# A change to a kernel

A Trainium2 kernel in raw Bass. Each change is traced through the code before it is run; then its result is given, and at the end why.

## The inputs

From the reference program:

~~~python
kernel_name = 'mk_seq_preln_d2_jaxref_r8_e4fa82'
~~~

The reference program's inputs, by name, type and shape:

~~~text
L0_attn_x: float32 [2, 1024, 256]
L0_attn_norm_w: float32 [256]
L0_attn_norm_b: float32 [256]
L0_attn_x_proj_w: float32 [256, 256]
L0_attn_dt_proj_w: float32 [256, 128]
L0_attn_dt_proj_b: float32 [256]
L0_attn_A_log: float32 [256, 64]
L0_attn_D_param: float32 [256]
L0_attn_out_proj_w: float32 [256, 256]
L0_ffn_Wg: float32 [256, 8]
L0_ffn_w1: float32 [8, 256, 1024]
L0_ffn_w2: float32 [8, 1024, 256]
L1_attn_Wq: float32 [256, 256]
L1_attn_bq: float32 [256]
L1_attn_Wk: float32 [256, 256]
L1_attn_bk: float32 [256]
L1_attn_Wv: float32 [256, 256]
L1_attn_bv: float32 [256]
L1_attn_Wo: float32 [256, 256]
L1_attn_bo: float32 [256]
L1_ffn_w_gate: float32 [1024, 256]
L1_ffn_w_up: float32 [1024, 256]
L1_ffn_w_down: float32 [256, 1024]
~~~

## The kernel

This version passes the check below. Parts that the changes do not touch are left out, as marked.

~~~python
from contextlib import ExitStack
from math import gcd
import numpy as np
import concourse.bass as bass
from concourse import mybir
P = 128
F32 = mybir.dt.float32
BF16 = mybir.dt.bfloat16
U32 = mybir.dt.uint32
ALU = mybir.AluOpType
ACT = mybir.ActivationFunctionType
AX = mybir.AxisListType
BATCH, SEQ, D = 2, 1024, 256
TOK = BATCH * SEQ
TILES = TOK // P
DH = D // P
RANK, STATE, CSPAN = 128, 64, 64
EXPERTS, FF = 8, 1024
CAP = -(-5 * TOK * 2 // (4 * EXPERTS))
SLOTS = EXPERTS * CAP
# ... lines 21 to 26 stand in the diff
        self.q, self.met = q, {}
    def wait_ge(self, sem, value):
        if value > self.met.get(id(sem), 0):
            self.q.wait_ge(sem, value)
            self.met[id(sem)] = value
class Tally:
    def __init__(self, sem):
        self.sem, self.n = sem, 0
    def up(self, by=1):
        self.n += by
        return by
class Kit:
    def __init__(self, nc, ctx):
        self.nc, self.ctx, self.named = nc, ctx, {}
        self.pe, self.act, self.dve = Queue(nc.tensor), Queue(nc.scalar), Queue(nc.vector)
        self.pool, self.sp = Queue(nc.gpsimd), Queue(nc.sync)
# ... lines 43 to 46 left out
        self.dve_own = Tally(self.sem("dve_own"))
        self.act_own = Tally(self.sem("act_own"))
    def sem(self, name):
        if name not in self.named:
            self.named[name] = self.ctx.enter_context(self.nc.semaphore("s_" + name))
        return self.named[name]
    def sb(self, name, shape, dt=F32, ctx=None):
        return (ctx or self.ctx).enter_context(self.nc.sbuf_tensor(name, shape, dt))
    def dram(self, name, shape, dt=F32):
        return self.nc.dram_tensor(name, shape, dt).ap()
class BankTable:
    def __init__(self, k, banks, keys):
        self.of, count = {}, k.products
        for u, key in enumerate(keys):
# ... lines 61 to 66 left out
    def bank(self, key):
        return self.banks[self.of[key][0]]
# ... lines 69 to 71 left out
    def is_evac(self, key):
        b, n = self.of[key]
        return self.evac[b], n + 1
# ... lines 75 to 79 left out
    def evacs(self, key):
        return self.evac[self.of[key][0]], 1
T = 64
CHUNKS = TOK // T
CPB = SEQ // T
G = 16
GROUPS = P // G
ROWG = 4
RCH = P // ROWG
LAG = 2
S = 8
# ... lines 91 to 95 left out
def build(nc, a, out):
    with ExitStack() as ctx:
        k = Kit(nc, ctx)
        sem = k.sem
        s = dict(parts_d=k.dram("parts_d", [NP, DH, P, TOK], BF16),
# ... lines 101 to 108 stand in the diff
        s |= dict(zip(("norm_w", "norm_b", "skip_w", "dt_b", "bq"), (cols[:, i, :] for i in range(5))))
        s["cols"] = cols
        k.pool.q.memset(s["eps"][:, :], EPS)
        k.pool.q.memset(s["one"][:, :], 1.0).then_inc(sem("ones"), 1)
# ... lines 113 to 119 stand in the diff
            selective_scan(k, a, s)
            nc.all_engine_barrier()
        rest(k, a, out, s)
PREPARE = (("moments", (0,)), ("scale", 0), ("turn", 0), ("moments", (1, 2, 3)), ("project", 0), ("scale", 1), ("softplus", 0),
           ("sum", 0), ("turn", 1), ("split", 0), ("project", 1), ("scale", 2), ("softplus", 1),
# ... lines 125 to 127 left out
    for step, blk in PREPARE:
# ... lines 129 to 137 left out
def load_rows(k, s, c):
# ... lines 139 to 142 left out
    for at in range(S):
        k.sp.q.dma_start(s["xdiag"][NP * DH * at:NP * DH * (at + 1), buf, :, at // 2].rearrange("r b d e -> r b (d e)"),
                         x_src[at]).then_inc(ld, 16)
    for dh in range(DH):
        k.sp.q.dma_start(s["bstat"][dh:ROWS:DH, buf, :, STATE * dh:STATE * (dh + 1)], b_src).then_inc(ld, 16)
    for g in range(ROWG):
        src = s["parts_d"][:, :, RCH * g:RCH * (g + 1), t].rearrange("k h p t -> (k h) p t")
        k.sp.q.dma_start(s["rows"][32 * g:32 * g + NP * DH, buf, :, :], src).then_inc(ld, 16)
# ... lines 151 to 155 left out
def prepare(k, a, s):
    pe, act, dve, pool, sp, sem = k.pe, k.act, k.dve, k.pool, k.sp, k.sem
    ident = s["ident"]
    with ExitStack() as ctx:
        sb = lambda name, shape, dt=F32: k.sb(name, shape, dt, ctx)
# ... lines 161 to 166 left out
        for n in range(2):
            dt_parts.append(sb(f"dt_parts{n}", [P, 3, DH, 512], BF16))
            x_parts.append(sb(f"x_parts{n}", [P, 3, 8 * D + 2], BF16))
            if n == 0:
# ... lines 171 to 176 left out
                mom = sb("mom", [P, TILES, 2])
                var = sb("var", [P, TILES])
        b_parts = sb("b_parts", [P, 4, 4, 3, STATE], BF16)
        x1 = sb("x1n", [P, TILES // 2, D])
# ... lines 181 to 185 left out
        rstd = sb("rstd", [P, 2, TILES])
        x_in = a["x"].rearrange("b (i p) d -> p (b i) d", p=P)
        table = BankTable(k, 8, prepare_products())
        tiles_of = lambda blk: range(4 * blk, 4 * blk + 4)
# ... lines 190 to 197 left out
        def on_sp():
# ... lines 199 to 203 left out
            for step, blk in PREPARE:
# ... lines 205 to 208 left out
                elif step == "split":
                    st = sem(f"parts_st{blk % 2}")
# ... lines 211 to 234 left out
        def on_pool():
            for n in range(2):
                ins = pool.q.memset(x_parts[n][:, :, :].bitcast(F32), 0.0)
            ins.then_inc(sem("words_zero"), 1)
            pool.q.memset(s["bstat"][:, :, :, :].bitcast(F32), 0.0)
            pool.q.memset(s["rows"][:, :, :, :].bitcast(F32), 0.0).then_inc(sem("diag_zero"), 1)
            pool.q.memset(s["zero"][:, :], 0.0)
            pool.q.memset(s["cstat"][:, :, :], 0.0).then_inc(sem("zeroed"), 1)
            pool.q.memset(s["xdiag"][:, 1].bitcast(F32), 0.0).then_inc(sem("xdiag_zero1"), 1)
            pool.wait_ge(sem("a_lo"), 1)
            for j in range(3):
                pool.q.dma_start(s["decay_parts_d"][j].rearrange("h p n -> p h n"), a_parts[:, j, :, :]
                                 ).then_inc(sem("a_parts_st"), 16)
            pool.wait_ge(sem("xh"), 1)
            pool.q.memset(s["astat"][:, :, :].bitcast(F32), 0.0).then_inc(sem("astat_zero"), 1)
            pool.wait_ge(sem("a_parts_st"), 48)
            pool.wait_ge(sem("astat_zero"), 1)
            for g in range(ROWG):
                for dh in range(DH):
                    for j, (first, n) in enumerate(((0, 3), (6, 2), (10, 1))):
                        row = 32 * g + first + dh
                        pool.q.dma_start(
                            s["astat"][row:row + 2 * n - 1:2, RCH * g:RCH * (g + 1), dh * STATE:(dh + 1) * STATE],
                            s["decay_parts_d"][j:j + 1, dh, RCH * g:RCH * (g + 1), :].broadcast_to([n, RCH, STATE])
                        ).then_inc(sem("astat_ld"), 16)
            for blk in range(4):
                x_dst = s["x_parts_d"][t5_of(blk)].rearrange("(u p i) m d e -> u p i m (d e)", u=2, i=2)
                for j, made in enumerate(("hi", "mid", "lo")):
                    for u in range(2):
                        if blk == 3 and j == 2:
                            continue
                        pool.wait_ge(sem("x_" + made), 2 * blk + u + 1)
                        for m, (moving, _) in enumerate(INPUT_PAIRS):
                            if moving == j:
                                pool.q.dma_start(x_dst[u, :, :, m, :], x_words(blk, u, j)
                                                 ).then_inc(sem(f"x_st{blk % 2}"), 16)
        def on_act():
            own = k.act_own
# ... lines 273 to 288 left out
                act.q.activation(sd[:, 0, t], mom[:, t, 1], ACT.Sqrt, bias=s["eps"][:, 0:1]).then_inc(sem("p_sd"), 1)
                act.wait_ge(sem("p_var"), n + 1)
                act.q.activation(sd[:, 1, t], var[:, t], ACT.Sqrt, bias=s["eps"][:, 0:1]).then_inc(sem("p_sd"), 1)
            def turn(blk):
                if blk >= 2:
                    act.wait_ge(sem("dtx"), blk - 1)
                for dh in range(DH):
                    key = ("xn", blk, dh)
                    act.wait_ge(*table.is_full(key))
                    act.q.activation(xn_t[:, blk % 2, dh, :], table.bank(key)[:, :], ACT.Identity, bias=s["norm_b"][:, dh:dh + 1],
                                     scale=s["norm_w"][:, dh:dh + 1]).then_inc(*table.evacs(key))
# ... lines 300 to 357 left out
        def on_dve():
            own = k.dve_own
# ... lines 360 to 392 left out
            def scale(blk):
# ... lines 394 to 396 left out
                for once, made in ((True, "x1n"), (False, "xh")):
                    for i in tiles_of(blk):
                        dst = x1[:, i % (TILES // 2), :] if once else xa[:, i, :]
# ... lines 400 to 540 left out
NR = 4
HS = 5
ZEROS = 4
CT = P // T
# ... lines 545 to 565 left out
def scan_schedule():
# ... lines 567 to 599 left out
    for gi in range(TOTAL + GROUPS + LAG + len(TILE_END)):
# ... lines 601 to 614 left out
        c_read, step = divmod(gi - LAG, GROUPS)
# ... lines 616 to 618 left out
        for at, what in TILE_END:
            ended, rest = divmod(gi - LAG - GROUPS - len(Y_STEPS) - at, GROUPS * CT)
            if rest == GROUPS * (CT - 1) and 0 <= ended < TILES:
                yield from finish(ended, what)
        if j == 0 and 1 <= c < CHUNKS - 1:
            yield ("load_parts", c + 1)
        if gi == GROUPS + 2:
# ... lines 626 to 632 stand in the diff
    while routing:
# ... lines 634 to 644 stand in the diff
        tri_f, tri = sb("r_tri_f", [P, 2, P]), sb("r_tri", [P, 2, P], BF16)
        decay = sb("decay", [P, NB, G, T])
# ... lines 647 to 651 left out
        y_sb = sb("y_sb", [P, 2, P])
        y_t = sb("y_t", [P, DH, P])
# ... lines 654 to 659 stand in the diff
        top_i = sb("r_top_i", e3, U32)
        top_f = sb("r_top_f", [P, NR, 2])
        red_ = sb("r_red", [P, 3, NR])
        ones = sb("r_ones", [P, NR])
        before = sb("r_before", [P, EXPERTS])
        rows, xdiag, bstat, x_flat = s["rows"], s["xdiag"], s["bstat"], a["x"].rearrange("b s d -> (b s) d")
# ... lines 666 to 671 left out
        n_carried = lambda gi: gi + 1 - GROUPS * (gi // (GROUPS * CPB) + 1)
        half_slot = lambda c, half: (2 * c + half) % HS
        first_d = lambda j, half: 64 * (j // 4) + 32 * half + 8 * (j % 4)
# ... lines 675 to 681 stand in the diff
            def load_epilogue(i):
# ... lines 683 to 690 left out
            for kind, *x in schedule:
                if kind == "load_parts":
                    c = x[0]
                    sp.wait_ge(sem("inputs"), GROUPS * (c - 1))
# ... lines 695 to 700 left out
                elif kind == "resid":
                    c = x[0]
                    sp.wait_ge(sem("z_free"), x1_at[c])
                    sp.q.dma_start(s["x1_d"][c * P:(c + 1) * P, :], x1o[:, c % NR, :]).then_inc(sem(f"x1_st{c % NR}"), 16)
                elif kind == "load_epilogue":
                    load_epilogue(x[0])
                elif kind == "load_weights":
# ... lines 708 to 719 stand in the diff
                        for w, name in zip(expert_weights(s["shared"]), ("w1", "w2")):
                            sp.q.dma_start(w[:, e], a[name][e]).then_inc(sem(f"w_expert{e}"), 16)
            for i in range(NR):
                sp.wait_ge(sem(f"x1_st{i}"), 16 * (TILES // NR))
        def on_pe():
# ... lines 725 to 736 left out
            def stream(gi):
# ... lines 738 to 746 left out
                for half in range(2):
                    d = slice(first_d(j, half), first_d(j, half) + 8)
                    for b in range(BLKS):
                        to = per_d(bank_in[gi % 2])[:, 8 * half:8 * half + 8, S * b:S * (b + 1)]
# ... lines 751 to 753 left out
            def y(c, js):
                if js[0] == 0:
                    pe.wait_ge(sem("scan"), GROUPS * (c + 1))
# ... lines 757 to 780 left out
            for kind, *x in schedule:
# ... lines 782 to 803 left out
                elif kind == "tr":
# ... lines 805 to 811 stand in the diff
                    ins.then_inc(sem("r_xT"), 1)
# ... lines 813 to 830 left out
        def on_act():
# ... lines 832 to 857 left out
            sds, exps, tiles, firsts = Tally(sem("r_mom")), Tally(sem("r_sub")), Tally(sem("r_xT")), Tally(sem("first"))
            for kind, *x in schedule:
# ... lines 860 to 875 left out
                elif kind == "y_out":
# ... lines 877 to 880 left out
                    for th in range(CT):
                        for half in range(2):
                            at = half_slot(CT * i + th, half) > half_slot(CT * i + th, 1 - half)
# ... lines 884 to 910 left out
        def on_dve():
            own = k.dve_own
# ... lines 913 to 917 left out
            def scan(gi):
# ... lines 919 to 934 left out
                dve.q.tensor_tensor_scan(
                    out=h[:, half_slot(c, half), ch:ch + G, :].rearrange("p d t -> p (d t)"),
                    data0=decay[:, gi % NB, :, :].rearrange("p d t -> p (d t)"), data1=bank_in[gi % 2],
                    initial=0.0, op0=ALU.mult, op1=ALU.add).then_inc(sem("scan"), 1)
            def done(ins):
                ins.then_inc(own.sem, own.up())
# ... lines 941 to 943 left out
            for kind, *x in schedule:
# ... lines 945 to 950 left out
                if kind == "resid":
# ... lines 952 to 954 left out
                    if c >= NR:
                        dve.wait_ge(sem(f"x1_st{c % NR}"), 16 * (c // NR))
# ... lines 957 to 964 left out
                blk, args = x[0], x[1:]
                first, n = ROUTED[blk]
                at, n3, b3 = first % NR, n * EXPERTS, [P, n, EXPERTS]
                logit, prob, place, kept, tmp, cum, cs, top = (
                    v[:, 0:n, :] for v in (logit_, prob_, place_, kept_, tmp_, cum_, cs_, top_))
                hots = (oh0_[:, 0:n, :], oh1_[:, 0:n, :])
                red, ind, tiles = red_[:, :, 0:n], ind_[:, 0:n, :], slice(first, first + n)
# ... lines 972 to 983 left out
                elif kind == "rstd":
                    sds.up()
                    dve.wait_ge(sds.sem, sds.n)
                    done(dve.q.reciprocal(rstd[:, 0:n], sd[:, 0:n]))
                elif kind == "norm":
                    settle()
                    dve.wait_ge(sem("r_mom"), blk + 1)
# ... lines 991 to 999 stand in the diff
                    dve.wait_ge(logits.sem, logits.n)
                    dve.q.tensor_copy(logit[:, args[0], :], bank_z[:, 256:256 + EXPERTS]).then_inc(sem("z_free"), 1)
                    z_logit = args[1] + 1
# ... lines 1003 to 1020 left out
                elif kind == "top":
# ... lines 1022 to 1024 left out
                    done(ins)
                elif kind == "index":
                    settle()
                    for i in range(n):
                        ins = dve.q.max_index(top_i[:, i, :], top[:, i, :], prob[:, i, :])
# ... lines 1030 to 1035 stand in the diff
                    for j in range(2):
                        ins = dve.q.tensor_tensor(hots[j], per_expert(erow[:, 0, :]), per_tile(top_f[:, 0:n, j]), ALU.is_equal)
                    done(ins)
                elif kind == "ind":
                    settle()
                    dve.q.tensor_tensor(ind[:, :, :], hots[0], hots[1], ALU.add).then_inc(sem("r_ind"), 1)
                elif kind == "place":
# ... lines 1043 to 1045 left out
                    dve.q.tensor_copy(flat(place), bank_z[:, 256:256 + n3]).then_inc(sem("z_free"), 1)
# ... lines 1047 to 1066 left out
                elif kind in ("pick", "keep"):
                    settle()
                    done(dve.q.tensor_tensor(tmp[:, :, :], hots[args[0]], place[:, :, :] if kind == "pick" else kept[:, :, :],
                                             ALU.mult))
                elif kind in ("where", "keeps"):
                    settle()
# ... lines 1073 to 1079 stand in the diff
                    settle()
                    dve.q.tensor_scalar(slots[:, args[0], tiles], red[:, 2, :], float(SLOTS), None, ALU.add
                                        ).then_inc(sem("r_slot"), 1)
        def on_pool():
            wait_prepared(k, pool)
            pool.q.memset(ones[:, :], 1.0)
            pool.q.memset(before[:, :], 0.0)
            for kind, *x in schedule:
# ... lines 1088 to 1094 stand in the diff
                    pool.wait_ge(sem("exp"), 2 * gi + 2)
                    if c % CPB:
                        n, whole = n_carried(gi), carry[:, gi % NB, :]
                        half, ch = divmod(G * j, P // 2)
                        pool.wait_ge(sem("scan"), gi - GROUPS + 1)
                        if n > NB:
                            pool.wait_ge(sem("handed_on"), n - NB)
                        pool.q.tensor_tensor(whole, first, h[:, half_slot(c - 1, half), ch:ch + G, T - 1], ALU.mult
                                             ).then_inc(sem("carry_made"), 1)
                        pool.wait_ge(sem("z_free"), u0_at[c])
                        pool.wait_ge(sem("carry_made"), 2 * n - 1)
                        d = 64 * half + 8 * (j % 4)
                        own = u0[:, c % 2, d:d + 64].rearrange("p (h i) -> p h i", h=2)[:, :, 0:8]
                        pool.q.tensor_tensor(whole.rearrange("p (h i) -> p h i", h=2), whole.rearrange("p (h i) -> p h i", h=2), own,
                                             ALU.add).then_inc(sem("carry_made"), 1)
                        pool.wait_ge(sem("carry_made"), 2 * n)
                    pool.q.memset(first, 0.0).then_inc(sem("carried"), 1)
# ... lines 1112 to 1118 stand in the diff
                        in_=xl[:, first % NR + i, :], in_offset=None, bounds_check=SLOTS - 1, oob_is_err=False
                    ).then_inc(sem("scattered"), 16)
            pool.wait_ge(sem("scattered"), 32 * TILES)
        on_sp()
        on_act()
        on_pe()
        on_dve()
        on_pool()
def expert_weights(shared):
    half = P * P // 4
# ... lines 1129 to 1138 stand in the diff
    half_cap = CAP // 2
    ident = s["ident"]
    t_keys = lambda e: [("t", e, dh, first, n) for dh in range(DH) for first, n in ((0, 4), (4, 1))]
    u_keys = lambda e: [("u", e, f, c) for f in range(FT) for c in range(2)]
    d_keys = lambda e: [("d", e, st) for st in range(ST)]
# ... lines 1144 to 1146 left out
    table = BankTable(k, 8, order)
    on_act = {key for u, key in enumerate(order) if u % 2 == 0}
# ... lines 1149 to 1153 left out
    def on_pe():
        def transposes(e):
            pe.wait_ge(sem(f"xd_ld{e % 2}"), 16 * (e // 2 + 1))
# ... lines 1157 to 1163 left out
        def up(e):
            weights_here(pe, e, "w1")
            for key in t_keys(e):
                pe.wait_ge(*table.is_evac(key))
            for key in u_keys(e):
                _, _, f, c = key
                pe.wait_ge(*table.is_free(key))
                for dh in range(DH):
                    ins = pe.q.matmul(table.bank(key)[:, 0:half_cap], w1[:, e % 2, dh, f * P:(f + 1) * P],
                                      xdt[:, e % 2, dh, c * half_cap:(c + 1) * half_cap], start=dh == 0, stop=dh == 1)
                ins.then_inc(*table.fulls(key))
        def down(e):
            weights_here(pe, e, "w2")
            for key in u_keys(e):
                pe.wait_ge(*table.is_evac(key))
            for key in d_keys(e):
                st = key[2]
# ... lines 1181 to 1200 left out
    def wait_room(q, key):
# ... lines 1202 to 1205 left out
            q.wait_ge(*table.is_full(("u", e - 2, FT - 1, 1)))
# ... lines 1207 to 1213 stand in the diff
                dst, n = place(key)
                wait_room(act, key)
# ... lines 1216 to 1237 stand in the diff
            if e >= 2:
                sp.wait_ge(*table.is_full(u_keys(e - 2)[-1]))
                sp.q.dma_start(w1[:, e % 2, :, :], a["w1"][e]).then_inc(sem(f"w1_ld{e % 2}"), 16)
                sp.wait_ge(*table.is_full(d_keys(e - 2)[-1]))
                sp.q.dma_start(w2[:, e % 2, :, :], a["w2"][e]).then_inc(sem(f"w2_ld{e % 2}"), 16)
# ... lines 1243 to 1261 stand in the diff
        x1 = sb("x1", [P, TILES, D])
        wts = dict(wq=sb("wq", [P, DH, D]), wkv=sb("wkv", [P, DH, 2 * D]), wo=sb("wo", [P, DH, D]),
                   brow=sb("brow", [P, 3, D]),
                   c_decay_row=sb("dec_row", [P, SEQ]), c_decay_col=sb("dec_col", [P, TILES // BATCH]),
                   c_mask=sb("mask", [P, P]),
                   w_gu=sb("wgu", [P, 2, DH, FF]), w_down=sb("wd", [P, FT, D]))
        def later():
            k.sp.q.dma_start(x1[:, :, :], s["x1_d"].rearrange("(i p) d -> p i d", p=P)).then_inc(k.sem("x1_ld"), 16)
            for name, tile in wts.items():
                k.sp.q.dma_start(tile[tuple(slice(None) for _ in tile.shape)], a[name]).then_inc(k.sem("w_rest"), 16)
# ... lines 1272 to 1274 left out
        with ExitStack() as ctx:
            second_layer(k, s, ctx, x1, wts, out)
# ... lines 1277 to 1283 stand in the diff
          ("attend", 2), ("attend", 3), ("gate_up", 0), ("norm", ("m", 1)), ("ao", 2), ("ao", 3)]
for _blk in range(BLOCKS):
    SECOND += ([("gate_up", _blk)] if _blk else [])
    SECOND += ([("tr", ("m", _blk + 1))] if _blk + 1 < BLOCKS else [])
    SECOND += ([("norm", ("m", _blk + 2))] if _blk + 2 < BLOCKS else [])
    SECOND += [("down", _blk)]
def second_products():
    for step, x in SECOND:
# ... lines 1292 to 1298 left out
        elif step == "ao":
            yield from (("ao", i) for i in range(NT * x, NT * x + NT))
        elif step == "gate_up":
            yield from (("g", x, f, j) for f in range(FT) for j in range(2))
        elif step == "down":
            yield from (("d", i) for i in range(NT * x, NT * x + NT))
# ... lines 1305 to 1311 stand in the diff
    xl = sb("xl", [P, 2, NT, D])
    xt = sb("xt", [P, 2, DH, 512])
    qt = sb("qt", [P, 2, TOK])
# ... lines 1315 to 1319 left out
    at = sb("at", [P, 2, 2, 512])
# ... lines 1321 to 1323 left out
    stats, mom = sb("l2_stats", [P, 2, TILES, 6]), sb("l2_mom", [P, 2, TILES, 2])
    sd, rstd = sb("l2_sd", [P, 2, TILES]), sb("l2_rstd", [P, 2, TILES])
    warm = sb("warm", [P, 1])
    out_v = out.rearrange("b (i p) d -> p (b i) d", p=P)
    table = BankTable(k, 6, second_products())
    bank_kv = k.banks[6:8]
    tiles_of = lambda blk: range(NT * blk, NT * (blk + 1))
# ... lines 1331 to 1350 stand in the diff
    def on_dve():
        own = k.dve_own
        dve.wait_ge(sem("w_rest"), all_weights)
# ... lines 1354 to 1366 stand in the diff
            for i in tiles:
                if w:
                    dve.wait_ge(*table.is_evac(("ao", i)))
                else:
                    dve.wait_ge(sem("x2"), i + 1)
                ins = dve.q.bn_stats(stats[:, w, i, :], xb[:, i, :])
            ins.then_inc(own.sem, own.up())
            dve.wait_ge(own.sem, own.n)
# ... lines 1375 to 1379 left out
            dve.q.reciprocal(rstd[:, w, t], sd[:, w, t]).then_inc(own.sem, own.up())
            dve.wait_ge(own.sem, own.n)
# ... lines 1382 to 1387 left out
        def qkv(blk):
            pos = 512 * blk % SEQ
            t5 = slice(512 * blk, 512 * (blk + 1))
            for hh in range(2):
                dve.wait_ge(*table.is_evac(("q", blk, hh)))
                dve.q.tensor_tensor(qt[:, hh, t5], qt[:, hh, t5], dec_row[:, pos:pos + 512], ALU.mult
                                    ).then_inc(sem("q_decayed"), 1)
            for i in tiles_of(blk):
# ... lines 1396 to 1400 left out
                dve.q.tensor_tensor(kv[:, w, 0, :], bank[:, 0:D], brow[:, 0, :], ALU.add).then_inc(own.sem, own.up())
                k_biased = own.n
                dve.q.tensor_tensor(va[:, w, :, 0:P], bank[:, D:2 * D].rearrange("p (h e) -> p h e", h=2),
                                    brow[:, 1, :].rearrange("p (h e) -> p h e", h=2), ALU.add
                                    ).then_inc(*table.evacs(key))
                dve.wait_ge(own.sem, k_biased)
                dve.q.tensor_scalar(kv[:, w, 1, :], kv[:, w, 0, :], 0.0, dec_col[:, i % PER_SEQ:i % PER_SEQ + 1],
                                    ALU.max, ALU.mult).then_inc(sem("kv_ready"), 1)
# ... lines 1409 to 1416 left out
        def attend(blk):
            for hh in range(2):
                kd, kn = ("den", blk, hh), ("num", blk, hh)
                dve.wait_ge(*table.is_full(kd))
                dve.q.tensor_scalar(den[:, hh, :], table.bank(kd)[:, :], 1e-6, None, ALU.add).then_inc(*table.evacs(kd))
                dve.wait_ge(*table.is_evac(kd))
                dve.q.reciprocal(den[:, hh, :], den[:, hh, :]).then_inc(own.sem, own.up())
                dve.wait_ge(own.sem, own.n)
                dve.wait_ge(*table.is_full(kn))
                if blk >= 2:
                    dve.wait_ge(*table.is_full(("ao", NT * (blk - 2) + NT - 1)))
                dve.q.tensor_tensor(at[:, blk % 2, hh, :], table.bank(kn)[:, :], den[:, hh, :], ALU.mult
                                    ).then_inc(*table.evacs(kn))
        def attention_out(blk):
            for i in tiles_of(blk):
# ... lines 1432 to 1434 left out
                dve.q.tensor_tensor(xb[:, i, :], table.bank(key)[:, 0:D], x1[:, i, :], ALU.add
                                    ).then_inc(*table.evacs(key))
        def gate_up(blk):
            for f in range(FT):
                key = ("g", blk, f, 1)
                dve.wait_ge(*table.is_evac(("g", blk, f, 0)))
                dve.wait_ge(*table.is_full(key))
                if blk >= 2:
                    dve.wait_ge(*table.is_full(("d", NT * (blk - 2) + NT - 1)))
                dve.q.tensor_tensor(gt[:, blk % 2, f, :], table.bank(key)[:, :], sil[:, f % 2, :], ALU.mult
                                    ).then_inc(*table.evacs(key))
        def down(blk):
            for n, i in enumerate(tiles_of(blk)):
# ... lines 1448 to 1451 left out
                dve.q.tensor_tensor(o[:, blk % 2, n, :], table.bank(key)[:, 0:D], xb[:, i, :], ALU.add
                                    ).then_inc(*table.evacs(key))
        for step, x in SECOND:
# ... lines 1455 to 1468 left out
                gate_up(x)
# ... lines 1470 to 1475 stand in the diff
            w, blk, no = int(key[0] == "m"), key[1], norm_no[key]
            t = slice(NT * blk, NT * (blk + 1))
            act.wait_ge(sem("l2_mom"), no + 1)
            act.q.activation(sd[:, w, t], mom[:, w, t, 1], ACT.Sqrt, bias=eps[:, 0:1]).then_inc(sem("l2_sd"), 1)
        def transposes(key):
            no = norm_no[key]
            for dh in range(DH):
                kt = ("t", key, dh)
                act.wait_ge(*table.is_full(kt))
                if no >= 2:
                    kind, blk = key_no[no - 2]
                    act.wait_ge(*table.is_full(("kv", NT * blk + NT - 1) if kind == "a" else ("g", blk, FT - 1, 1)))
                act.q.copy(xt[:, no % 2, dh, :], table.bank(kt)[:, :]).then_inc(*table.evacs(kt))
        for step, x in SECOND:
# ... lines 1490 to 1495 left out
            elif step == "qkv":
                for hh in range(2):
                    key = ("q", x, hh)
                    act.wait_ge(*table.is_full(key))
                    act.q.activation(qt[:, hh, 512 * x:512 * (x + 1)], table.bank(key)[:, :], ACT.Relu,
                                     bias=s["bq"][:, hh:hh + 1]).then_inc(*table.evacs(key))
            elif step == "gate_up":
                for f in range(FT):
                    key = ("g", x, f, 0)
                    act.wait_ge(*table.is_full(key))
                    if f >= 2 or x:
                        act.wait_ge(*table.is_evac(("g", x, f - 2, 1) if f >= 2 else ("g", x - 1, f + FT - 2, 1)))
                    act.q.activation(sil[:, f % 2, :], table.bank(key)[:, :], ACT.Silu).then_inc(*table.evacs(key))
    def on_pe():
# ... lines 1510 to 1520 left out
        def qkv(blk):
            u = norm_no["a", blk] % 2
            for dh in range(DH):
                pe.wait_ge(*table.is_evac(("t", ("a", blk), dh)))
# ... lines 1525 to 1558 left out
        def attention_out(blk):
            for hh in range(2):
                pe.wait_ge(*table.is_evac(("num", blk, hh)))
# ... lines 1562 to 1568 left out
        def gate_up(blk):
            u = norm_no["m", blk] % 2
            for dh in range(DH):
                pe.wait_ge(*table.is_evac(("t", ("m", blk), dh)))
# ... lines 1573 to 1580 left out
        def down(blk):
            for f in range(FT):
                pe.wait_ge(*table.is_evac(("g", blk, f, 1)))
# ... lines 1584 to 1590 left out
        for step, x in SECOND:
# ... lines 1592 to 1599 left out
            elif step == "gate_up":
                gate_up(x)
# ... lines 1602 to 1607 stand in the diff
                sp.wait_ge(*table.is_evac(("d", i - 1)))
                sp.wait_ge(*table.is_evac(("d", i)))
                sp.q.dma_start(out_v[:, i - 1:i + 1, :], o[:, blk % 2, n - 1:n + 1, :]
                               ).then_inc(sem(f"out_st{blk % 2}"), 16)
        for b in range(2):
            sp.wait_ge(sem(f"out_st{b}"), 32 * (BLOCKS // 2))
# ... lines 1614 to 1618 left out
def lay_out(v):
    f = np.ascontiguousarray
    halves_t = lambda w: w.T.reshape(DH, P, w.shape[0]).transpose(1, 0, 2)
    col = lambda w: w.reshape(DH, P).T
# ... lines 1623 to 1636 left out
    decay = np.exp(-pos / np.float32(SEQ)).astype(np.float32)
    head = np.arange(P) // DK
    bk, bv, bo = (v["L1_attn_" + n] for n in ("bk", "bv", "bo"))
    z |= {
# ... lines 1641 to 1646 stand in the diff
        "w_gate8": v["L0_ffn_Wg"].reshape(DH, P, EXPERTS).transpose(1, 0, 2),
        "w1": v["L0_ffn_w1"].reshape(EXPERTS, DH, P, FF).transpose(0, 2, 1, 3),
        "w2": v["L0_ffn_w2"].reshape(EXPERTS, FT, P, D).transpose(0, 2, 1, 3),
# ... lines 1650 to 1668 left out
~~~

## The check

Each version is built for the chip and then run in the instruction-level simulator with its race detector on. The run must end, and the outputs must be finite and agree with the reference within bounds. A version can fail by a data race, a semaphore race, a deadlock, NaN or inf, wrong values, a read of memory that it has not written, or a refusal by the build. The simulator fills memory that was never written with NaN and refuses most reads of bytes that still belong to an earlier tile. The race detector takes semaphore waits and drains, with what follows from them, as order. Queue order serves between TensorE's matmuls and transposes, except in the row-tile case below; on another engine it does not order a compute instruction's write after an earlier compute instruction's read, whatever the distance. It also counts as data races, when nothing orders them, two engines on one PSUM bank and 32-partition quadrant, reads included; two matmuls from different row tiles of one tiling mode into one bank and quadrant; and two Pool instructions in which different Q7 cores both read or both write the same 16 partitions, the cores being counted from each operand's start partition. A wait on an engine's compute instruction covers its earlier compute instructions. Most reads of SBUF or PSUM bytes last written under another tensor's name are refused, padding included.

## Change 1, to the kernel above

~~~diff
--- before.py
+++ after.py
@@ -21,6 +21,8 @@
 ST = CAP // P
 FT = FF // P
 HEADS, DK = 16, 16
+TOKEN, TOP, GATE = D, D + 1, D + 2
+DX = D + 4
 EPS = 1e-5
 class Queue:
     def __init__(self, q):
@@ -101,8 +103,8 @@
                  x_parts_d=k.dram("x_parts_d", [TOK, NP, D, 2], BF16), b_parts_d=k.dram("b_parts_d", [TOK, NP, STATE], BF16),
                  decay_parts_d=k.dram("decay_parts_d", [3, DH, P, STATE], BF16),
                  skip_d=k.dram("skip_d", [P, DH, TOK]), x1_d=k.dram("x1_d", [TOK, D]),
-                 disp_d=k.dram("disp_d", [SLOTS + 1, D]), eout_d=k.dram("eout_d", [SLOTS + 1, D]),
-                 ident=k.sb("ident", [P, P]), eps=k.sb("eps", [P, 1]), gates=k.sb("gates", [P, 2, TILES]),
+                 disp_d=k.dram("disp_d", [SLOTS, DX]), picked_d=k.dram("picked_d", [2 * TOK, D]),
+                 ident=k.sb("ident", [P, P]), eps=k.sb("eps", [P, 1]),
                  slots=k.sb("slots", [P, 2, TILES], U32), shared=k.sb("shared", [P, P * P // 2]),
                  one=k.sb("one", [P, 1]))
         cols = k.sb("cols", [P, 5, DH])
@@ -113,7 +115,7 @@
         with ExitStack() as scan_ctx:
             sb = lambda name, shape, dt=F32: k.sb(name, shape, dt, scan_ctx)
             s |= dict(cmat=sb("cmat", [P, BATCH, CSPAN]), cstat=sb("cstat", [P, CSPAN, 32]),
-                      rows=sb("rows", [P, 2, RCH, T], BF16), zero=sb("zero", [P, D]),
+                      rows=sb("rows", [P, 2, RCH, T], BF16), zero=sb("zero", [P, DX]),
                       xdiag=sb("xdiag", [P, 2, BLKS, S // 2, P, 2], BF16), bstat=sb("bstat", [P, 2, BLKS, P], BF16),
                       astat=s["shared"][:, :].bitcast(BF16).rearrange("p (c m) -> p c m", m=P))
             prepare(k, a, s)
@@ -626,7 +628,7 @@
             yield from (("load_epilogue", 0), ("load_weights",))
         if gi == 2 * GROUPS + 2:
             yield ("load_epilogue", 1)
-        if j == GROUPS // 2 and 4 <= c < 4 + ZEROS:
+        if j == GROUPS // 2 and 4 <= c < 4 + 2 * ZEROS:
             yield ("zero_slots", c - 4)
         if gi == TOTAL - 1:
             yield ("load_experts",)
@@ -634,11 +636,11 @@
         yield from advance()
 def selective_scan(k, a, s):
     pe, act, dve, pool, sp, sem = k.pe, k.act, k.dve, k.pool, k.sp, k.sem
-    ident, eps, gates, slots = s["ident"], s["eps"], s["gates"], s["slots"]
+    ident, eps, slots = s["ident"], s["eps"], s["slots"]
     with ExitStack() as ctx:
         sb = lambda name, shape, dt=F32: k.sb(name, shape, dt, ctx)
         h = sb("h", [P, HS, P // 2, T])
-        x1o, xl = sb("x1o", [P, NR, D]), sb("r_xl", [P, NR, D])
+        x1o, xl = sb("x1o", [P, NR, D]), sb("r_xl", [P, NR, DX])
         logit_, prob_, oh0_, oh1_, place_, kept_, tmp_, cum_, cs_, top_ = (
             sb("r_" + n, [P, NR, EXPERTS]) for n in ("logit", "prob", "oh0", "oh1", "place", "kept", "tmp", "cum", "cs", "top"))
         xt = sb("r_xt", [P, DH, P])
@@ -654,6 +656,7 @@
         e3 = [P, NR, EXPERTS]
         wg = sb("r_wg", [P, DH, EXPERTS])
         erow = sb("r_erow", [P, 2, EXPERTS])
+        token = sb("r_token", [P, 1, TILES])
         stats, mom = sb("r_stats", [P, NR, 6]), sb("r_mom", [P, NR, 2])
         sd, rstd = sb("r_sd", [P, NR]), sb("r_rstd", [P, NR])
         ind_ = sb("r_ind", e3, BF16)
@@ -675,7 +678,8 @@
         weights = ((w_out, "w_out", "w_out"),
                    (wg, "w_gate8", "route_w"),
                    (tri_f, "c_tri", "route_w"),
-                   (erow, "c_erow", "route_w"))
+                   (erow, "c_erow", "route_w"),
+                   (token, "c_token", "route_w"))
         per_d = lambda bank: bank.rearrange("p (d t) -> p d t", t=T)
         flat = lambda t: t.rearrange("p i e -> p (i e)")
         def on_sp():
@@ -708,12 +712,17 @@
                     for tile, name, done in weights:
                         sp.q.dma_start(tile[:, :, :], a[name]).then_inc(sem(done), 16)
                 elif kind == "zero_slots":
-                    n, rows = x[0], SLOTS // ZEROS
                     sp.wait_ge(sem("zeroed"), 1)
-                    sp.q.dma_start(s["disp_d"][rows * n:rows * (n + 1), :].rearrange("(p r) d -> p r d", p=P),
-                                   s["zero"][:, :].unsqueeze(1).broadcast_to([P, rows // P, D])).then_inc(sem("zeros"), 16)
-                    if n == 0:
-                        sp.q.dma_start(s["eout_d"][SLOTS:SLOTS + 1, :], s["zero"][0:1, :]).then_inc(sem("zeros"), 16)
+                    if x[0] < ZEROS:
+                        n, rows = x[0], SLOTS // ZEROS
+                        sp.q.dma_start(s["disp_d"][rows * n:rows * (n + 1), :].rearrange("(p r) d -> p r d", p=P),
+                                       s["zero"][:, :].unsqueeze(1).broadcast_to([P, rows // P, DX])
+                                       ).then_inc(sem("zeros"), 16)
+                    else:
+                        n, rows = x[0] - ZEROS, 2 * TOK // ZEROS
+                        sp.q.dma_start(s["picked_d"][rows * n:rows * (n + 1), :].rearrange("(p r) d -> p r d", p=P),
+                                       s["zero"][:, 0:D].unsqueeze(1).broadcast_to([P, rows // P, D])
+                                       ).then_inc(sem("picked_zeros"), 16)
                 elif kind == "load_experts":
                     sp.wait_ge(sem("inputs"), TOTAL)
                     for e in range(2):
@@ -805,7 +814,7 @@
                     blk, i, z = x
                     at = ROUTED[blk][0] % NR
                     pe.wait_ge(normed.sem, blk + 1)
-                    pe.wait_ge(sem("route_w"), 48)
+                    pe.wait_ge(sem("route_w"), 64)
                     pe.wait_ge(sem("z_free"), z)
                     for dh in range(DH):
                         ins = pe.q.transpose(bank_z[:, dh * P:(dh + 1) * P], xl[:, at + i, dh * P:(dh + 1) * P], ident[:, :])
@@ -991,9 +1000,11 @@
                     if blk and at == 0:
                         dve.wait_ge(sem("scattered"), 32 * first)
                     for i in range(n):
-                        ins = dve.q.tensor_scalar(xl[:, at + i, :], x1o[:, at + i, :], mom[:, i, 0:1], rstd[:, i:i + 1],
+                        ins = dve.q.tensor_scalar(xl[:, at + i, 0:D], x1o[:, at + i, :], mom[:, i, 0:1], rstd[:, i:i + 1],
                                                   ALU.subtract, ALU.mult)
                     ins.then_inc(sem("r_normed"), 1)
+                    dve.wait_ge(sem("route_w"), 64)
+                    dve.q.tensor_copy(xl[:, at:at + n, TOKEN], token[:, 0, tiles])
                     n_normed += 1
                 elif kind == "logit":
                     logits.up()
@@ -1030,6 +1041,7 @@
                     done(ins)
                 elif kind == "float":
                     settle()
+                    dve.q.tensor_copy(xl[:, at:at + n, TOP], top_i[:, 0:n, 0])
                     done(dve.q.tensor_copy(top_f[:, 0:n, :], top_i[:, 0:n, 0:2]))
                 elif kind == "hot":
                     settle()
@@ -1073,7 +1085,7 @@
                     done(dve.q.tensor_reduce(red[:, int(kind == "keeps"), :], tmp[:, :, :], AX.X, ALU.add))
                 elif kind == "gate":
                     settle()
-                    dve.q.tensor_tensor(gates[:, args[0], tiles], top[:, :, args[0]], red[:, 1, :], ALU.mult)
+                    dve.q.tensor_tensor(xl[:, at:at + n, GATE + args[0]], top[:, :, args[0]], red[:, 1, :], ALU.mult)
                     done(dve.q.scalar_tensor_tensor(red[:, 2, :], red[:, 0, :], float(-SLOTS), red[:, 1, :], ALU.add,
                                                     ALU.mult))
                 elif kind == "slot":
@@ -1088,7 +1100,7 @@
                 if kind == "stream":
                     gi = x[0]
                     if gi == GROUPS * CPB // 4:
-                        pool.wait_ge(sem("route_w"), 48)
+                        pool.wait_ge(sem("route_w"), 64)
                         pool.q.tensor_copy(tri[:, :, :], tri_f[:, :, :]).then_inc(sem("tri"), 1)
                     c, j = divmod(gi, GROUPS)
                     first = decay[:, gi % NB, :, 0]
@@ -1112,7 +1124,7 @@
                 elif kind == "scatter":
                     blk, i, j = x
                     first, t = ROUTED[blk][0], ROUTED[blk][0] + i
-                    pool.wait_ge(sem("zeros"), 16 * (ZEROS + 1))
+                    pool.wait_ge(sem("zeros"), 16 * ZEROS)
                     pool.wait_ge(sem("r_slot"), 2 * blk + 2)
                     pool.q.indirect_dma_start(
                         out=s["disp_d"], out_offset=bass.IndirectOffsetOnAxis(ap=slots[:, j, t:t + 1], axis=0),
@@ -1129,10 +1141,13 @@
     return (shared[:, 0:half].rearrange("p (e h f) -> p e h f", e=2, h=DH),
             shared[:, half:].rearrange("p (e f d) -> p e f d", e=2, f=FT))
 def experts(k, a, s, ctx, later):
-    pe, act, dve, sp, sem = k.pe, k.act, k.dve, k.sp, k.sem
+    pe, act, dve, pool, sp, sem = k.pe, k.act, k.dve, k.pool, k.sp, k.sem
     sb = lambda name, shape, dt=F32: k.sb(name, shape, dt, ctx)
     w1, w2 = expert_weights(s["shared"])
-    xd = sb("xd", [P, 2, ST, D])
+    xd = sb("xd", [P, 2, ST, DX])
+    second = sb("second", [P, EXPERTS, ST])
+    gate = sb("gate", [P, EXPERTS, ST])
+    to_f, to = sb("to_f", [P, EXPERTS, ST]), sb("to", [P, EXPERTS, ST], U32)
     xdt = sb("xdt", [P, 2, DH, CAP])
     hid = sb("hid", [P, 2, FT, CAP])
     eo = sb("eo", [P, 2, ST, D])
@@ -1207,7 +1222,7 @@
         elif kind == "u":
             q.wait_ge(*table.is_full(("d", e - 2, ST - 1)))
         else:
-            q.wait_ge(sem(f"eo_st{e % 2}"), 16 * (e // 2))
+            q.wait_ge(sem(f"eo_st{e % 2}"), 16 * ST * (e // 2))
     def on_act_engine():
         for key in order:
             if key in on_act:
@@ -1216,22 +1231,46 @@
                 act.wait_ge(*table.is_full(key))
                 if key[0] == "u":
                     act.q.activation(dst, table.bank(key)[:, 0:n], ACT.Relu).then_inc(*table.evacs(key))
+                elif key[0] == "d":
+                    act.wait_ge(sem("slot_info"), key[1] + 1)
+                    act.q.activation(dst, table.bank(key)[:, 0:n], ACT.Copy, scale=gate[:, key[1], key[2]:key[2] + 1]
+                                     ).then_inc(*table.evacs(key))
                 else:
                     act.q.copy(dst, table.bank(key)[:, 0:n]).then_inc(*table.evacs(key))
     def on_dve():
+        own = k.dve_own
+        def done(ins):
+            ins.then_inc(own.sem, own.up())
+            dve.wait_ge(own.sem, own.n)
+        def slot_info(e):
+            col = lambda i: xd[:, e % 2, :, i]
+            dve.wait_ge(sem(f"xd_ld{e % 2}"), 16 * (e // 2 + 1))
+            done(dve.q.tensor_scalar(second[:, e, :], col(TOP), float(e), None, ALU.not_equal))
+            dve.q.scalar_tensor_tensor(to_f[:, e, :], second[:, e, :], float(TOK), col(TOKEN), ALU.mult, ALU.add)
+            done(dve.q.tensor_tensor(gate[:, e, :], col(GATE + 1), col(GATE), ALU.subtract))
+            dve.q.tensor_scalar(to[:, e, :], to_f[:, e, :], float(2 * TOK), None, ALU.add)
+            done(dve.q.tensor_tensor(gate[:, e, :], gate[:, e, :], second[:, e, :], ALU.mult))
+            dve.q.tensor_tensor(gate[:, e, :], gate[:, e, :], col(GATE), ALU.add).then_inc(sem("slot_info"), 1)
         for key in order:
+            if key == u_keys(key[1])[0]:
+                slot_info(key[1])
             if key not in on_act:
                 dst, n = place(key)
                 wait_room(dve, key)
                 dve.wait_ge(*table.is_full(key))
                 if key[0] == "u":
                     dve.q.tensor_scalar(dst, table.bank(key)[:, 0:n], 0.0, None, ALU.max).then_inc(*table.evacs(key))
+                elif key[0] == "d":
+                    dve.wait_ge(sem("slot_info"), key[1] + 1)
+                    dve.q.tensor_scalar(dst, table.bank(key)[:, 0:n], gate[:, key[1], key[2]:key[2] + 1], None, ALU.mult
+                                        ).then_inc(*table.evacs(key))
                 else:
                     dve.q.tensor_copy(dst, table.bank(key)[:, 0:n]).then_inc(*table.evacs(key))
     def on_sp():
         def load(e):
             if e >= 2:
                 sp.wait_ge(*table.is_full(t_keys(e - 2)[-1]))
+                sp.wait_ge(sem("slot_info"), e - 1)
             sp.q.dma_start(xd[:, e % 2, :, :],
                            s["disp_d"][e * CAP:(e + 1) * CAP, :].rearrange("(s p) d -> p s d", p=P)
                            ).then_inc(sem(f"xd_ld{e % 2}"), 16)
@@ -1243,19 +1282,24 @@
         load(0)
         load(1)
         later()
+        for e in range(2, EXPERTS):
+            load(e)
+    def on_pool():
+        pool.wait_ge(sem("picked_zeros"), 16 * ZEROS)
         for e in range(EXPERTS):
+            pool.wait_ge(sem("slot_info"), e + 1)
             for key in d_keys(e):
-                sp.wait_ge(*table.is_evac(key))
-            sp.q.dma_start(s["eout_d"][e * CAP:(e + 1) * CAP, :].rearrange("(s p) d -> p s d", p=P),
-                           eo[:, e % 2, :, :]).then_inc(sem(f"eo_st{e % 2}"), 16)
-            if e + 2 < EXPERTS:
-                load(e + 2)
-        for e in range(2):
-            sp.wait_ge(sem(f"eo_st{e}"), 16 * (EXPERTS // 2))
+                st = key[2]
+                pool.wait_ge(*table.is_evac(key))
+                pool.q.indirect_dma_start(
+                    out=s["picked_d"], out_offset=bass.IndirectOffsetOnAxis(ap=to[:, e, st:st + 1], axis=0),
+                    in_=eo[:, e % 2, st, :], in_offset=None, bounds_check=2 * TOK - 1, oob_is_err=False
+                ).then_inc(sem(f"eo_st{e % 2}"), 16)
     on_sp()
     on_pe()
     on_act_engine()
     on_dve()
+    on_pool()
 def rest(k, a, out, s):
     with ExitStack() as keep:
         sb = lambda name, shape, dt=F32: k.sb(name, shape, dt, keep)
@@ -1277,7 +1321,7 @@
 NT = 4
 BLOCKS = TILES // NT
 PER_SEQ = TILES // BATCH
-SECOND = [("gather", 0), ("gather", 1), ("ready", 0), ("tr", ("a", 0)), ("ready", 1), ("gather", 2), ("gather", 3),
+SECOND = [("ready", 0), ("tr", ("a", 0)), ("ready", 1),
           ("qkv", 0), ("tr", ("a", 1)), ("ready", 2), ("qkv", 1), ("bias", 0), ("bias", 1), ("heads", 0),
           ("tr", ("a", 2)), ("attend", 0), ("qkv", 2), ("ready", 3), ("attend", 1), ("ao", 0), ("tr", ("a", 3)),
           ("ao", 1), ("norm", ("m", 0)), ("qkv", 3), ("bias", 2), ("bias", 3), ("heads", 1), ("tr", ("m", 0)),
@@ -1305,7 +1349,7 @@
 def second_layer(k, s, ctx, x1, wts, out):
     pe, act, dve, pool, sp, sem = k.pe, k.act, k.dve, k.pool, k.sp, k.sem
     sb = lambda name, shape, dt=F32: k.sb(name, shape, dt, ctx)
-    gates, slots, ident, eps = s["gates"], s["slots"], s["ident"], s["eps"]
+    ident, eps = s["ident"], s["eps"]
     wq, wkv, wo, brow, dec_row, dec_col, mask, wgu, wd = wts.values()
     xb = sb("xb", [P, TILES, D])
     got = sb("got", [P, 2, 2, NT, D])
@@ -1331,20 +1375,15 @@
     norm_no = {("a", b): b for b in range(BLOCKS)} | {("m", b): BLOCKS + b for b in range(BLOCKS)}
     key_no = {n: key for key, n in norm_no.items()}
     all_weights = 16 * len(wts)
+    def placed(q):
+        for i in range(2):
+            q.wait_ge(sem(f"eo_st{i}"), 16 * ST * (EXPERTS // 2))
     def on_pool():
+        placed(pool)
         pool.q.memset(va[:, :, :, P:P + 1], 1.0).then_inc(sem("va_ones"), 1)
         pool.wait_ge(sem("w_rest"), all_weights)
         for step, x in SECOND:
-            if step == "gather":
-                if x >= 2:
-                    pool.wait_ge(sem("x2"), NT * (x - 1))
-                for n, i in enumerate(tiles_of(x)):
-                    for j in range(2):
-                        pool.q.indirect_dma_start(
-                            out=got[:, x % 2, j, n, :], out_offset=None, in_=s["eout_d"],
-                            in_offset=bass.IndirectOffsetOnAxis(ap=slots[:, j, i:i + 1], axis=0)
-                        ).then_inc(sem(f"gather{i % 8}"), 16)
-            elif step == "bias":
+            if step == "bias":
                 for i in tiles_of(x):
                     pool.wait_ge(sem("x2"), i + 1)
                     pool.q.tensor_tensor(x1[:, i, :], xb[:, i, :], brow[:, 2, :], ALU.add).then_inc(sem("x2b"), 1)
@@ -1354,13 +1393,14 @@
         dve.wait_ge(sem("x1_ld"), 16)
         dve.wait_ge(sem("va_ones"), 1)
         def combine(blk):
-            for n, i in enumerate(tiles_of(blk)):
-                dve.wait_ge(sem(f"gather{i % 8}"), 32 * (i // 8 + 1))
-                dve.q.scalar_tensor_tensor(xb[:, i, :], got[:, blk % 2, 0, n, :], gates[:, 0, i:i + 1], x1[:, i, :],
-                                           ALU.mult, ALU.add).then_inc(own.sem, own.up())
-                dve.wait_ge(own.sem, own.n)
-                dve.q.scalar_tensor_tensor(xb[:, i, :], got[:, blk % 2, 1, n, :], gates[:, 1, i:i + 1], xb[:, i, :],
-                                           ALU.mult, ALU.add).then_inc(sem("x2"), 1)
+            flat = lambda v: v.rearrange("p n d -> p (n d)")
+            tiles = slice(NT * blk, NT * (blk + 1))
+            dve.wait_ge(sem(f"got{blk % 2}"), 32 * (blk // 2 + 1))
+            dve.q.tensor_tensor(flat(xb[:, tiles, :]), flat(got[:, blk % 2, 0, :, :]), flat(x1[:, tiles, :]), ALU.add
+                                ).then_inc(own.sem, own.up())
+            dve.wait_ge(own.sem, own.n)
+            dve.q.tensor_tensor(flat(xb[:, tiles, :]), flat(got[:, blk % 2, 1, :, :]), flat(xb[:, tiles, :]), ALU.add
+                                ).then_inc(sem("x2"), NT)
         def norm(key):
             w, blk, no = int(key[0] == "m"), key[1], norm_no[key]
             tiles = tiles_of(blk)
@@ -1470,6 +1510,7 @@
             elif step == "down":
                 down(x)
     def on_act():
+        placed(act)
         act.wait_ge(sem("w_rest"), all_weights)
         act.q.activation(warm[:, :], eps[:, 0:1], ACT.Sqrt)
         def norm(key):
@@ -1602,6 +1643,14 @@
             elif step == "down":
                 down(x)
     def on_sp():
+        placed(sp)
+        for blk in range(BLOCKS):
+            if blk >= 2:
+                sp.wait_ge(sem("x2"), NT * (blk - 1))
+            for j in range(2):
+                at = TOK * j + 512 * blk
+                sp.q.dma_start(got[:, blk % 2, j, :, :], s["picked_d"][at:at + 512, :].rearrange("(n p) d -> p n d", p=P)
+                               ).then_inc(sem(f"got{blk % 2}"), 16)
         for blk in range(BLOCKS):
             for n in (1, 3):
                 i = NT * blk + n
@@ -1641,6 +1690,7 @@
         "c_tri": np.stack([np.triu(np.ones((P, P)), 1), np.ones((P, P))], 1).astype(np.float32),
         "c_erow": np.broadcast_to(np.stack([np.arange(EXPERTS), CAP * np.arange(EXPERTS)]).astype(np.float32),
                                   (P, 2, EXPERTS)),
+        "c_token": (np.arange(TOK).reshape(TILES, P).T[:, None, :] - 2 * TOK).astype(np.float32),
         "c_decay_row": np.broadcast_to(decay, (P, SEQ)),
         "c_decay_col": decay.reshape(SEQ // P, P).T,
         "c_mask": (head[:, None] == head[None, :]).astype(np.float32),
~~~

### Trace

1. The diff, in order.
- Constants TOKEN=256, TOP=257, GATE=258, DX=260.
- DRAM `disp_d` becomes [SLOTS, DX]. `picked_d` [2*TOK, D] replaces `eout_d`, and `gates` goes.
- `zero` and `r_xl` widen to DX; `r_token` is added and loaded on `route_w`, whose waits go from 48 to 64.
- `zero_slots` runs for 8 chunks; the second four clear `picked_d` on a new semaphore `picked_zeros`.
- DVE writes columns TOKEN, TOP, GATE and GATE+1 of `xl`.
- In `experts`: new `second`, `gate`, `to_f`, `to`, `slot_info`; evacuation of `d` scales by `gate`; Pool scatters `eo` into `picked_d`; `eo_st` now counts 16*ST per expert.
- In the second layer: gathers become SP loads on `got0/got1`, `placed` waits are added, and `combine` becomes two block-wide adds.

2. Sizes. CAP = ceil(20480/32) = 640, ST = 5, SLOTS = 5120. For `disp_d`, 5120/4 = 1280 rows, 10 per partition, with source [128,10,260]. For `picked_d`, 4096/4 = 1024 rows, 8 per partition, with source [128,8,256]. Shapes agree, and the rows are covered exactly. Condition `4 <= c < 4 + 2 * ZEROS` gives c = 4..11, below CHUNKS = 32. `zeros` ends at 64, which equals the wait `16 * ZEROS`; the fifth increment went away with `eout_d`.

3. `route_w`. Four loads give 64. PE, Pool and DVE all wait for the full 64 in the printed lines. `c_token` is [128,1,16], matching `token[:, :, :]`. The load is scheduled at gi = GROUPS+2, before the first tile has ended, so DVE's new wait adds no cycle.

4. Are all 260 columns of `xl` written before the scatter reads them? Columns 0:D come from "norm", 256 from the token copy, 257 from "float", and 258 and 259 from "gate" with args 0 and 1. The copies lack increments, but `pool.wait_ge(sem("r_slot"), 2 * blk + 2)` waits on later DVE instructions and so covers them. Reuse of slots sits behind `dve.wait_ge(sem("scattered"), 32 * first)`, ahead of the TOKEN write. This closes.

5. Destination arithmetic. A filled slot holds token-4096, so `to` = token + 2048*second, within 0..4095. An empty slot holds zeros: for e = 0, second = 0 and `to` = 4096; otherwise 6144. Both exceed `bounds_check=2 * TOK - 1` and are dropped. Gate is G0 + second*(G1-G0), correct for either choice. Dropped choices keep the cleared rows, so zero is added. Values hold.

6. Chains in `slot_info`. `second` is waited for by `done`. `to_f` precedes the `gate` subtraction, whose `done` covers it before `to` reads it. Both in-place updates of `gate` follow a `done` of the previous one. The last instruction raises `slot_info`, covering `to`. Pool, ACT and DVE wait for `slot_info` at e+1 before using `gate` or `to`. Reloading `xd` for e = 2 waits for `slot_info` 1, expert 0's turn, and for the transposes. For e = 7 it waits for 6, covering experts 0..5. This closes.

7. `eo` reuse. Expert 2 waits for `eo_st0` = 80, which is five scatters of 16; expert 7 waits for `eo_st1` = 240. No scatter of expert 2 is issued before an evacuation that itself waited for 80, so other increments cannot fill the count. `placed` waits for 320 on each parity on Pool, ACT and SP; DVE waits for `va_ones`, raised after Pool's `placed`. All later uses of `picked_d` and `eo` are ordered.

8. Second layer. Blocks 0 and 1 fill both `got` buffers, and block 2 waits for x2 >= 4, both adds of block 0 being done. `got0` is 32 then 64, matching `32 * (blk // 2 + 1)`. The x2 increment of NT keeps totals at 16. Row 512*blk + 128*n + p matches the token order. aside, the output stores come after these loads on SP, with no cycle.

9. Who orders the end of the new clearing DMAs? They are issued on SP at c = 8..11 and read the SBUF tensor `zero`:
`s["zero"][:, 0:D].unsqueeze(1)...).then_inc(sem("picked_zeros"), 16)`.
The only printed wait is `pool.wait_ge(sem("picked_zeros"), 16 * ZEROS)` at the top of Pool's work in `experts`. That orders the DRAM writes ahead of Pool's scatters. But `zero` belongs to `scan_ctx`, which closes after `selective_scan` and `nc.all_engine_barrier()`. Formerly every DMA reading `zero` counted in `zeros`, which Pool waited for before its first scatter, hence before the barrier. Now half of the reads have no wait there: SP's tail waits for `x1_st`, Pool's for `scattered`.

10. Does the barrier or the queue cover them? The Trainium skill's DMA page says DMAs issued from one engine are not ordered by that queue; the full completion count of a DMA's own semaphore shows that it landed. Engines reaching the barrier do not thereby wait for these DMAs on SP. The `x1_st` stores are later DMAs with other semaphores, so they say nothing of `picked_zeros`.

11. Does anything write the freed bytes without that wait? In `scan_ctx`, `cmat` takes 512 bytes, `cstat` 8192, `rows` 8192; `zero` then lies at relative 16896..17936. In `rest`, with stack placement, `x1` takes 0..16384 and `wq` (2*256*4 = 2048 bytes) 16384..18432, right over `zero`. `later()` loads `wq` on SP after `load(0)` and `load(1)`, neither of which waits for `picked_zeros`. Pool's wait is on another queue, and no printed wait takes it to SP before that load. So a DMA read of `zero` and a DMA write of `wq` share bytes without order. Placement rests on the allocator reusing closed contexts, and lines 1272 to 1274 are hidden, but they follow the definition of `later`'s loads rather than order them visibly.

12. Remaining operands: ACT Copy with a [P,1] SBUF scale and DVE `tensor_scalar` from PSUM into SBUF are legal forms; space grows by small amounts.

13. Weighing: arithmetic, counts and deadlock checks close. The one open point is the unwaited read of `zero` beyond its context, against the `wq` load. In real time the clears finish long before, so values would stay right, but a detector that goes by waits should report a data race first.

Verdict before the run: it fails with a data race (chance of passing: 30 in 100).

### Result

The version passed the check. It also gave the right result on a Trainium2 chip.

## Why change 1 passed

A near version failed with a data race:

~~~text
RaceCondition: Single-core race (core 0)
WRITE(xd) without proper synchronization with prior op READ(xd) which is DVE instruction #715, but this WRITE is only synchronized with DVE instructions through #714. The current op is SDMA packets on HWDGE queue of SP (qSPDynamicHW) engines 0,1,2,3,4,5,6,7,8,9,10,11,12,13,14,15 (#573 on engine 0).
[cut]
~~~

From that version to this one:

~~~diff
--- before.py
+++ after.py
@@ -1253,5 +1253,5 @@
             dve.q.tensor_tensor(gate[:, e, :], gate[:, e, :], col(GATE), ALU.add).then_inc(sem("slot_info"), 1)
         for key in order:
-            if key == u_keys(key[1])[0] or key == u_keys(key[1])[1] and u_keys(key[1])[0] in on_act:
+            if key == u_keys(key[1])[0]:
                 slot_info(key[1])
             if key not in on_act:
~~~

The easiest break is the reuse of `xd`. `slot_info(e)` reads its last columns on DVE, and SP refills the same half for the expert two later. SP waits with `sp.wait_ge(sem("slot_info"), e - 1)`, a count that is right only if each expert raises `slot_info` once. The line `if key == u_keys(key[1])[0]:` makes it so: for e = 2 the wait is 1, for e = 7 it is 6, and each covers the expert that last used that half.

The near version also called `slot_info` at `u_keys(key[1])[1]` when the first `u` key was on ACT. The first call's closing instruction already meets the wait, while the repeated call still reads `xd`. The message fits: the SP write is ordered through DVE #714, but READ(xd) is #715. Likely #714 is the first call's increment and #715 the repeat's `col(TOP)` read, with no evacuation between, because that first key is ACT's. The message prints no expert.

The rule comes from the message: a wait covers instructions up to the one that met it, not a later reader. The transposes' wait does not cover DVE's reads.

The trace in hindsight. Steps 9 to 11 went wrong. Step 10 said the `x1_st` stores "say nothing of `picked_zeros`". The suspicion was about the clears' reads of `zero`. The Trainium skill's DMA page says that when a later descriptor of one queue on one engine completes, an earlier one has finished reading, though not writing.

The clears and the `x1_st` stores both issue from SP and both have 128 as slowest dimension, so they use the same 16 engines. The clears end at c = 11, stores follow for later tiles, and SP's tail waits for `16 * (TILES // NR)` = 64 on each `x1_st`. So by that page `zero` had been read before `later()` loads `wq`, even with step 11's overlap. Step 11 is right that no printed wait takes Pool's `picked_zeros` wait to SP, but its conclusion that the two DMAs "share bytes without order" is false, since SP's own `x1_st` waits order the reads. The writes are closed separately by Pool's 64 on `picked_zeros`. That the detector accepted it on this ground is likely; no run isolates it.

Step 6 counted `slot_info` correctly.

To carry over. When a buffer's reload waits on a count, check that each user raises it exactly as often as the count assumes, the last time after its last read. For a DMA source being freed, ask about the reads: a waited later DMA on the same queue and engines shows that the reads ended.
